# A change to a kernel

A Trainium2 kernel in raw Bass. Each change is traced through the code before it is run; then its result is given, and at the end why.

## The inputs

From the reference program:

~~~python
kernel_name = 'mk_prb_d4_jaxref_r8_2caa55'
~~~

The reference program's inputs, by name, type and shape:

~~~text
L0_attn_x: float32 [1, 2048, 128]
L0_attn_ln_g: float32 [128]
L0_attn_ln_b: float32 [128]
L0_attn_W_in: float32 [128, 512]
L0_attn_conv_w: float32 [256, 4]
L0_attn_conv_b: float32 [256]
L0_attn_W_x: float32 [256, 40]
L0_attn_W_dt: float32 [8, 256]
L0_attn_b_dt: float32 [256]
L0_attn_A_log: float32 [256, 16]
L0_attn_Dskip: float32 [256]
L0_attn_W_out: float32 [256, 128]
L0_ffn_w_gate: float32 [352, 128]
L0_ffn_w_up: float32 [352, 128]
L0_ffn_w_down: float32 [128, 352]
L1_attn_Wq: float32 [128, 128]
L1_attn_bq: float32 [128]
L1_attn_Wk: float32 [128, 128]
L1_attn_bk: float32 [128]
L1_attn_Wv: float32 [128, 128]
L1_attn_bv: float32 [128]
L1_attn_Wa: float32 [128, 1]
L1_attn_ba: float32 [1]
L1_attn_Wb: float32 [128, 1]
L1_attn_bb: float32 [1]
L1_attn_Wg: float32 [128, 128]
L1_attn_bg: float32 [128]
L1_attn_Wo: float32 [128, 128]
L1_attn_bo: float32 [128]
L1_ffn_router_w: float32 [8, 128]
L1_ffn_W1: float32 [8, 128, 512]
L1_ffn_b1: float32 [8, 512]
L1_ffn_W2: float32 [8, 512, 128]
L1_ffn_b2: float32 [8, 128]
L2_attn_Wq: float32 [128, 128]
L2_attn_bq: float32 [128]
L2_attn_Wk: float32 [128, 128]
L2_attn_bk: float32 [128]
L2_attn_Wv: float32 [128, 128]
L2_attn_bv: float32 [128]
L2_ffn_w_gate: int32 [384, 128]
L2_ffn_w_up: int32 [384, 128]
L2_ffn_w_down: int32 [128, 384]
L3_attn_Wq: float32 [128, 128]
L3_attn_bq: float32 [128]
L3_attn_Wk: float32 [128, 128]
L3_attn_bk: float32 [128]
L3_attn_Wv: float32 [128, 128]
L3_attn_bv: float32 [128]
L3_attn_Wo: float32 [128, 128]
L3_attn_bo: float32 [128]
L3_attn_m: float32 [16]
L3_ffn_w_gate: int32 [384, 128]
L3_ffn_w_up: int32 [384, 128]
L3_ffn_w_down: int32 [128, 384]
~~~

## The kernel

This version passes the check below. Parts that the changes do not touch are left out, as marked.

~~~python
import numpy as np
import concourse.bass as bass
from concourse import mybir
from contextlib import ExitStack
F32 = mybir.dt.float32
BF16 = mybir.dt.bfloat16
F32R = mybir.dt.float32r
I32 = mybir.dt.int32
U32 = mybir.dt.uint32
ALU = mybir.AluOpType
ACT = mybir.ActivationFunctionType
AX = mybir.AxisListType
P = 128
T = 2048
TILES = T // P
BLK = 512
NBLK = T // BLK
TPB = BLK // P
# ... lines 19 to 28 left out
    def sb(self, name, shape, dt=F32):
        return self.stack.enter_context(self.nc.sbuf_tensor(f"{self.name}_{name}", shape, dt))
# ... lines 31 to 36 left out
def keep_clock(nc, S, bank, n):
    for _ in range(n):
        nc.tensor.transpose(bank[:, 0:P], S.ident[:, :], S.ident[:, :])
# ... lines 40 to 43 left out
def blk(b):
    return bass.ts(b, BLK)
# ... lines 46 to 49 left out
class FfnWeights:
    def __init__(self, nc, S, W, layers, ph, banks):
        self.nc, self.S, self.W, self.layers, self.banks = nc, S, W, layers, banks
# ... lines 53 to 55 left out
    def sync(self, sp):
        for n, layer in enumerate(self.layers):
            for i, w in enumerate(("w_gate", "w_up")):
                sp.dma_start(self.raw[:, n, i, :, :], self.W[f"L{layer}_ffn_{w}"].rearrange("(f p) d -> p f d", p=P)).then_inc(self.loaded, 16)
            sp.dma_start(self.raw[:, n, 2, :, :], self.W[f"L{layer}_ffn_w_down"].rearrange("p (f d) -> p f d", f=HT)).then_inc(self.loaded, 16)
    def scalar_cast(self, act, n):
        act.wait_ge(self.loaded, 48 * len(self.layers))
        self.nc.scalar.activation(self.wf[:, n // 3, n % 3, :, :], self.raw[:, n // 3, n % 3, :, :], ACT.Copy).then_inc(self.cast, 1)
    def tensor(self, pe, n):
# ... lines 65 to 67 left out
        for f in range(HT):
            last = self.nc.tensor.transpose(self.banks[n % len(self.banks)][:, bass.ts(f, P)], self.wf[:, n // 3, n % 3, f, :], self.S.ident[:, :])
        last.then_inc(self.turned, 1)
    def scalar(self, act, n):
# ... lines 72 to 74 left out
        self.nc.scalar.activation(dst, self.banks[n % len(self.banks)][:, 0:HID], ACT.Copy, scale=1.0 if n % 3 < 2 else QSCALE).then_inc(self.copied, 1)
DI, DS, DC, DR = 256, 16, 4, 8
JT = DI // P
FF0 = 352
FT0 = 3
Q16 = 16
FP4_MAGIC = 1.5 * 2.0 ** 22
# ... lines 82 to 87 stand in the diff
    for i, make in enumerate((
            lambda: nc.vector.tensor_reduce(amax, src, AX.X, ALU.max, apply_absolute_value=True),
            lambda: nc.vector.tensor_scalar(scale, amax, 1.0 / 6.0, 1e-12, ALU.mult, ALU.max),
            lambda: nc.vector.reciprocal(inv, scale),
# ... lines 92 to 96 left out
def fp4_round(nc, pool, tmp, steps, ready, n):
# ... lines 98 to 102 left out
    nc.gpsimd.tensor_tensor(a, a, scale.unsqueeze(2).broadcast_to(list(a.shape)), ALU.mult).then_inc(ready, 1)
def layer0_phases(nc, S, W):
    with Phase(nc, "l0") as big:
        XM = big.sb("XM", [P, DC - 1 + T + 13])
        UC = big.sb("UC", [P, JT, T])
# ... lines 108 to 119 stand in the diff
        negA = big.sb("negA", [P, JT, DS])
        diagD = big.sb("diagD", [P, JT, P])
        wraw = big.sb("wraw", [P, 9 * P])
        wgT = big.sb("wgT", [P, 2, FF0])
        wdT = big.sb("wdT", [P, FT0, P])
# ... lines 125 to 129 left out
        bc_rows = nc.dram_tensor("bc_rows", (2 * DS, T), F32, kind="Internal").ap()
        third = cols[:, 8:9]
        xqT = UC[:, 0, :]
        zeroed, ln_loaded, cw_loaded, win_loaded, proj_loaded, ffn_loaded, rest_loaded = (
            big.sem(n) for n in ("zeroed", "ln_loaded", "cw_loaded", "win_loaded", "proj_loaded", "ffn_loaded", "rest_loaded"))
        RING, CRING, HRING = 5, 3, 4
# ... lines 136 to 138 left out
        KIND = "DPDPTGGTGGTGTGTG" + "TGTGTGTGTTGTGTTG" + 2 * "TGTGTTGTGTGTTGTG"
        LAST = STEPS - 1
        number = lambda n: KIND[:n].count(KIND[n])
        by_pe = [n for n in range(STEPS) if KIND[n] in "TG"]
        turns = lambda n: sum(m < n for m in by_pe)
        BC = DR + DS
        GROUP = [slice(0, TPB), slice(TPB, TILES)]
        with Phase(nc, "l0s") as ph:
            W2, SHIFT = JT * BLK, 16
            HW = BLK + 4 * SHIFT
            PADS = (STEPS - 1) // RING * SHIFT
            SPOT = JT * HW
            HCS = PADS + RING * SPOT
            ring = ph.sb("ring", [P, HCS + CRING * W2])
            pair = lambda at: ring[:, at:at + W2].rearrange("p (j t) -> p j t", j=JT)
            def h(n):
                at = PADS + n % RING * SPOT - n // RING * SHIFT
                return ring[:, at:at + SPOT].rearrange("p (j t) -> p j t", j=JT)[:, :, 0:BLK]
            hc = [pair(HCS + i * W2) for i in range(CRING)]
            c_rest = ph.sb("c_rest", [P, T + 16])
            b_all = ph.sb("b_all", [P, HRING * BLK + 16])
            c_wide = [v[:, 2 + at:2 + at + 2 * BLK].rearrange("p (s t) -> p s t", s=2)
                      for v in (c_rest, S.XF) for at in (0, 2 * BLK)]
            b_wide = [b_all[:, 2 + i * BLK:2 + (i + 1) * BLK] for i in range(HRING)]
            q_of = [pair(PADS), pair(PADS + SPOT)] + [S.OUTF[:, i * W2:(i + 1) * W2].rearrange("p (j t) -> p j t", j=JT) for i in range(2)]
            ln_of = [pair(PADS + 2 * SPOT), hc[1]] + [DTU[:, :, blk(b)] for b in (2, 3)]
# ... lines 165 to 167 left out
            bT = wins[:, :, :].rearrange("p k d -> p (k d)")[:, 0:TILES * BC].rearrange("p (n c) -> p n c", c=BC)
# ... lines 169 to 178 left out
            stats = ph.sb("stats", [P, TILES, 6])
            mv = ph.sb("mv", [P, TILES, 2])
            sd, rstd, v2, sd2, g2, shift2 = (ph.sb(n, [P, TILES]) for n in ("sd", "rstd", "v2", "sd2", "g2", "shift2"))
# ... lines 182 to 187 left out
            (u_done, u_ready, z_done, z_ready, dbc_done, dbc_ready, dt_done, abs_ready, max_ready, ex_ready, q_ready, ln_ready, series, softened,
             dt_ready, dtu_ready, expd, negA_ready, diagD_ready) = (
                ph.sem(n) for n in ("u_done", "u_ready", "z_done", "z_ready", "dbc_done", "dbc_ready", "dt_done", "abs_ready", "max_ready",
                                    "ex_ready", "q_ready", "ln_ready", "series", "softened", "dt_ready", "dtu_ready", "expd", "negA_ready", "diagD_ready"))
            bc_stored = [ph.sem(f"bc_stored{b}") for b in range(NBLK)]
            decay = lambda n, j: S.bank[2 * (n % 2) + j]
            bank_b, bank_t, bank_y = S.bank[4], S.bank[5], S.bank[6:8]
            y_of = lambda k, j: bank_y[k // 2][:, (k % 2 * JT + j) * P:(k % 2 * JT + j + 1) * P]
            b_spread, bu_dve, bu_pool, decay_ready, h_ready, hc_ready, y_added, gated = (
                ph.sem(n) for n in ("b_spread", "bu_dve", "bu_pool", "decay_ready", "h_ready", "hc_ready", "y_added", "gated"))
            gate_turned, gate_kept, rows_turned, rows_kept = (ph.sem(n) for n in ("gate_turned", "gate_kept", "rows_turned", "rows_kept"))
            last_ready, b_turned, b_kept, dtu_turned, dtu_kept, dtu_late, weighted, diag_ready, bu_turned = (
                ph.sem(n) for n in ("last_ready", "b_turned", "b_kept", "dtu_turned", "dtu_kept", "dtu_late", "weighted", "diag_ready", "bu_turned"))
# ... lines 201 to 206 stand in the diff
                @block.sync
# ... lines 208 to 219 stand in the diff
                            if KIND[n] == "P":
                                i = number(n)
                                if i >= HRING:
                                    sp.wait_ge(bu_pool, i - HRING + 1)
                                sp.dma_start(b_wide[i % HRING], bc_rows[n % DS:n % DS + 1, block_of(n)].broadcast_to([P, BLK])).then_inc(b_loaded[i % HRING], 16)
                    col = lambda w, j: W["L0_attn_" + w][j * P:(j + 1) * P].rearrange("(p a) -> p a", a=1)
                    sp.dma_start(cw[0:1, :], W["L0_attn_conv_w"].rearrange("(a d) k -> a (d k)", a=1)).then_inc(cw_loaded, 16)
                    sp.dma_start(win[:, :], W["L0_attn_W_in"]).then_inc(win_loaded, 16)
                    for i, w in enumerate(("ln_g", "ln_b")):
                        sp.dma_start(cols[:, i:i + 1], col(w, 0)).then_inc(ln_loaded, 16)
                    for i, w in enumerate(("conv_b", "b_dt")):
# ... lines 231 to 237 stand in the diff
                        sp.dma_start(wraw[:, 3 * i * P:(3 * i + 2) * P].rearrange("p (f d) -> p f d", f=2),
                                     src[0:2 * P, :].rearrange("(f p) d -> p f d", p=P)).then_inc(ffn_loaded, 16)
                        sp.dma_start(wraw[0:FF0 - 2 * P, (3 * i + 2) * P:(3 * i + 3) * P], src[2 * P:FF0, :]).then_inc(ffn_loaded, 16)
                    sp.dma_start(down, W["L0_ffn_w_down"]).then_inc(ffn_loaded, 16)
# ... lines 242 to 254 left out
                def _(pe):
                    def turn(b):
# ... lines 257 to 259 left out
                        for k in range(TPB):
                            last = nc.tensor.transpose(S.bank[5][:, bass.ts(k, P)], S.TMPT[:, b * TPB + k, :], S.ident[:, :])
# ... lines 262 to 273 left out
                    def gate_in(b):
                        for i in range(2):
                            if b:
                                pe.wait_ge(z_ready, 2 * (b - 1) + i + 1)
                            for k in range(2):
                                at = DC - 1 + b * BLK + (2 * i + k) * P
                                last = nc.tensor.matmul(S.bank[2 + i][:, k * DI:(k + 1) * DI], XM[:, at:at + P], win[:, DI:2 * DI],
                                                        start=True, stop=True)
# ... lines 282 to 299 stand in the diff
                            pe.wait_ge(xm_ready, NBLK)
                        else:
                            pe.wait_ge(w_copied, i)
                        for f in range(FT0):
                            n = min(P, FF0 - f * P)
                            if i < 2:
                                last = nc.tensor.transpose(S.bank[5][:, f * P:f * P + P], wraw[:, (3 * i + f) * P:(3 * i + f + 1) * P], S.ident[:, :])
                            else:
# ... lines 308 to 326 stand in the diff
                        else:
                            pe.wait_ge(dtu_late, b - 1)
                        if i:
                            pe.wait_ge(bu_dve, KIND[:b * DS or DS // 2].count("D"))
# ... lines 331 to 336 left out
                        bank = bank_b if i else bank_t
                        for k in range(2):
                            for j in range(JT):
                                at = b * BLK + (2 * i + k) * P
                                last = nc.tensor.transpose(bank[:, (k * JT + j) * P:(k * JT + j + 1) * P], DTU[:, j, at:at + P], S.ident[:, :])
                        last.then_inc(dtu_turned, 1)
                    def turn_input(n):
                        i = number(n)
                        pe.wait_ge(weighted, i + 1)
                        for j in range(JT):
                            pe.wait_ge(h_ready, JT * (n - 2) + j + 1)
                            for k in range(TPB):
                                last = nc.tensor.transpose(decay(n, j)[:, bass.ts(k, P)], buT[i % 2][:, k, j * P:(j + 1) * P], S.ident[:, :])
                            last.then_inc(bu_turned, 1)
                    def spread_input(n):
                        i = number(n)
# ... lines 353 to 360 left out
                    def add_y(n):
                        if n % DS == 0:
                            if n:
                                pe.wait_ge(gated, n // DS)
                            else:
                                pe.wait_ge(max_ready, JT * NBLK)
                                pe.wait_ge(diagD_ready, 1)
                            for k in range(TPB):
                                for j in range(JT):
                                    at = n // DS * BLK + k * P
                                    nc.tensor.matmul(y_of(k, j), UC[:, j, at:at + P], diagD[:, j, :], start=(k % 2 == 0 and j == 0), stop=False)
# ... lines 372 to 375 left out
                        for k in range(TPB):
                            for j in range(JT):
                                last = nc.tensor.matmul(y_of(k, j), hc[n % CRING][:, j, bass.ts(k, P)], S.ident[:, :],
                                                        start=False, stop=(n % DS == DS - 1 and k % 2 == 1 and j == JT - 1), is_transpose=True)
                        last.then_inc(y_added, 1)
                    def turn_gated(b, i):
# ... lines 382 to 385 left out
                        for k in range(2):
                            for j in range(JT):
                                last = nc.tensor.transpose(bank_t[:, (2 * j + k) * P:(2 * j + k + 1) * P],
# ... lines 389 to 426 left out
                    for n in range(STEPS + 1):
                        if n + 2 < STEPS and KIND[n + 2] == "T":
# ... lines 429 to 436 left out
                        if n and (n < DS or n % DS != 1):
                            if n > DS and n % DS == 2:
                                add_y(n - 2)
                            if n == STEPS - 1:
                                pe.wait_ge(rows_kept, NBLK - 1)
                                keep_clock(nc, S, bank_t, 14)
# ... lines 443 to 448 left out
                    keep_clock(nc, S, bank_t, 9)
                @block.scalar
                def _(act):
                    def deviations(i):
                        rows = GROUP[i]
                        act.wait_ge(moments_ready, i + 1)
                        nc.scalar.activation(sd[:, rows], mv[:, rows, 1], ACT.Sqrt, bias=S.eps[:, 0:1]).then_inc(sd_ready, 1)
                        act.wait_ge(v2_ready, i + 1)
                        nc.scalar.activation(sd2[:, rows], v2[:, rows], ACT.Sqrt, bias=S.eps[:, 0:1]).then_inc(sd2_ready, 1)
# ... lines 458 to 465 left out
                        if b == 0:
                            act.wait_ge(ln_loaded, 32)
                        nc.scalar.activation(XM[:, DC - 1 + b * BLK:DC - 1 + (b + 1) * BLK], S.bank[5][:, :], ACT.Identity,
                                             bias=b_col, scale=g_col).then_inc(xm_ready, 1)
# ... lines 470 to 476 stand in the diff
                            act.wait_ge(z_done, 2 * b + i + 1)
# ... lines 478 to 487 stand in the diff
                        nc.scalar.activation(DTU[:, :, blk(b)], DTU[:, :, blk(b)], ACT.Exp, scale=-1.0).then_inc(ex_ready, 1)
                    def square(b):
                        act.wait_ge(ex_ready, b + 1)
                        act.wait_ge(zeroed, 4)
                        nc.scalar.activation(q_of[b], DTU[:, :, blk(b)], ACT.Square, bias=third[:, 0:1], scale=3.0 ** -0.5).then_inc(q_ready, 1)
                    def logarithm(b):
# ... lines 494 to 496 left out
                        nc.scalar.activation(ln_of[b], DTU[:, :, blk(b)], ACT.Ln, bias=S.one_col[:, 0:1]).then_inc(ln_ready, 1)
                    def keep_weight(i):
                        act.wait_ge(w_turned, i + 1)
                        if i < 2:
                            nc.scalar.activation(wgT[:, i, :], S.bank[5][:, 0:FF0], ACT.Copy).then_inc(w_copied, 1)
                        else:
                            nc.scalar.activation(wdT[:, 0:2, :], S.bank[5][:, 0:2 * P].rearrange("p (f d) -> p f d", f=2), ACT.Copy)
                            nc.scalar.activation(wdT[0:96, 2, :], S.bank[5][0:96, 2 * P:3 * P], ACT.Copy).then_inc(w_copied, 1)
                    def forget(n, j):
# ... lines 506 to 508 left out
                                act.wait_ge(h_ready, JT * by_pe[i - 2] + j + 1)
                        elif n >= 2:
                            act.wait_ge(h_ready, JT * (n - 2) + j + 1)
                        if n % DS == 0 and j == 0:
                            act.wait_ge(dt_ready, n // DS + 1)
# ... lines 514 to 520 stand in the diff
                            act.wait_ge(dt_ready, 3)
                        elif b:
                            act.wait_ge(bu_turned, JT * turns((b - 1) * DS))
                        for i in range(2):
                            act.wait_ge(dtu_turned, 2 * b + i + 1)
                            nc.scalar.activation(dtuT[b % 2][:, 2 * i:2 * i + 2, :], (bank_b if i else bank_t)[:, :].rearrange("p (k c) -> p k c", k=2),
                                                 ACT.Copy).then_inc(dtu_kept, 1)
                    def weight(n):
                        i = number(n)
                        if i >= 2:
                            act.wait_ge(bu_turned, JT * (turns([m for m in by_pe if KIND[m] == "T"][i - 2]) + 1))
                        act.wait_ge(b_kept, 1)
                        act.wait_ge(dtu_kept, 2 * (n // DS + 1))
                        for k in range(TPB):
                            last = nc.scalar.activation(buT[i % 2][:, k, :], dtuT[n // DS % 2][:, k, :], ACT.Identity,
                                                        scale=bT[:, n // DS * TPB + k, DR + n % DS:DR + n % DS + 1])
                        last.then_inc(weighted, 1)
                    def keep_gated(b, i):
                        act.wait_ge(gate_turned, 2 * b + i + 1)
                        at = b * BLK + i * 2 * P
                        nc.scalar.activation(DTU[:, :, at:at + 2 * P], bank_t[:, :].rearrange("p (j c) -> p j c", j=JT), ACT.Copy).then_inc(gate_kept, 1)
                    def keep_rows(b):
                        act.wait_ge(rows_turned, b + 1)
                        nc.scalar.activation(xqT[:, blk(b)], bank_t[:, :], ACT.Copy).then_inc(rows_kept, 1)
# ... lines 545 to 571 left out
                    nc.scalar.activation(negA[:, :, :], alog[:, :, :], ACT.Copy, scale=-1.0).then_inc(negA_ready, 1)
# ... lines 573 to 617 left out
                def _(pool):
                    def keep_norm(b):
                        pool.wait_ge(normed, b + 1)
                        pool.wait_ge(normed2, b + 1)
                        rows = slice(b * TPB, (b + 1) * TPB)
# ... lines 623 to 626 left out
                    def scaled_u(b):
                        pool.wait_ge(dt_ready, b + 1)
                        nc.gpsimd.tensor_tensor(DTU[:, :, blk(b)], DT[:, :, blk(b)], UC[:, :, blk(b)], ALU.mult).then_inc(dtu_ready, 1)
                    def input_of(n):
# ... lines 631 to 640 left out
                        nc.gpsimd.tensor_tensor(h(n)[:, :, :], DTU[:, :, block_of(n)], wide(b_wide[i % HRING]), ALU.mult).then_inc(bu_pool, 1)
# ... lines 642 to 650 left out
                    def diagonal(n):
# ... lines 652 to 657 left out
                        row = bT[:, n // DS * TPB:(n // DS + 1) * TPB, DR + n % DS:DR + n % DS + 1]
# ... lines 659 to 672 left out
                    nc.gpsimd.tensor_tensor(w3, wa, tw[1].unsqueeze(2).broadcast_to(list(wa.shape)), ALU.mult).then_inc(wq_ready, 1)
# ... lines 674 to 691 left out
                def _(dve):
# ... lines 693 to 704 left out
                    def second_variance(i):
                        rows = GROUP[i]
                        dve.wait_ge(sd_ready, i + 1)
                        nc.vector.reciprocal(rstd[:, rows], sd[:, rows]).then_inc(norm_steps, 1)
                        dve.wait_ge(norm_steps, 4 * i + 1)
                        nc.vector.tensor_tensor(v2[:, rows], mv[:, rows, 1], rstd[:, rows], ALU.mult).then_inc(norm_steps, 1)
                        dve.wait_ge(norm_steps, 4 * i + 2)
                        nc.vector.tensor_tensor(v2[:, rows], v2[:, rows], rstd[:, rows], ALU.mult).then_inc(v2_ready, 1)
                    def second_gain(i):
                        rows = GROUP[i]
                        dve.wait_ge(sd2_ready, i + 1)
                        nc.vector.reciprocal(g2[:, rows], sd2[:, rows]).then_inc(norm_steps, 1)
                        dve.wait_ge(norm_steps, 4 * i + 3)
                        nc.vector.tensor_tensor(g2[:, rows], g2[:, rows], rstd[:, rows], ALU.mult).then_inc(norm_steps, 1)
                        dve.wait_ge(norm_steps, 4 * i + 4)
                        nc.vector.scalar_tensor_tensor(shift2[:, rows], mv[:, rows, 0], -1.0, g2[:, rows], ALU.mult, ALU.mult).then_inc(gains_ready, 1)
# ... lines 721 to 731 left out
                    def positive(b):
                        for j in range(JT):
                            dve.wait_ge(abs_ready, JT * b + j + 1)
                            nc.vector.tensor_scalar(DT[:, j, blk(b)], S.bank[6 + j][:, :], b_dt[j], 0.0, ALU.add, ALU.max).then_inc(max_ready, 1)
                    def power_series(b):
                        dve.wait_ge(q_ready, b + 1)
                        nc.vector.scalar_tensor_tensor(q_of[b], q_of[b], 13.0 / 16.0, DTU[:, :, blk(b)], ALU.add, ALU.mult).then_inc(series, 1)
# ... lines 739 to 742 left out
                    def add_soft(b):
                        dve.wait_ge(softened, b + 1)
                        dve.wait_ge(max_ready, JT * (b + 1))
                        nc.vector.tensor_tensor(DT[:, :, blk(b)], DT[:, :, blk(b)], q_of[b], ALU.add).then_inc(dt_ready, 1)
                    def scaled_u(b):
# ... lines 748 to 754 stand in the diff
                            dve.wait_ge(dtu_late, n // DS - 1)
                        if n >= RING:
                            dve.wait_ge(hc_ready, n - RING + 1)
                        nc.vector.tensor_tensor(h(n)[:, :, :], DTU[:, :, block_of(n)], wide(bank_b[:, :]), ALU.mult).then_inc(bu_dve, 1)
                    def scan(n, j):
                        i = number(n)
# ... lines 761 to 811 left out
                    for j in range(JT):
                        last = nc.vector.tensor_scalar(diagD[:, j, :], S.ident[:, :], dskip[j], None, ALU.mult)
# ... lines 814 to 845 left out
        with Phase(nc, "l0f") as ph:
            UT = 2
            NU, UW, SETS = TILES // UT, UT * P, 3
# ... lines 849 to 872 left out
            with ph.block() as block:
# ... lines 874 to 877 left out
                def _(dve):
# ... lines 879 to 884 left out
                    def scales(u):
# ... lines 886 to 899 left out
                        for k in range(UT):
                            t = u * UT + k
                            nc.vector.scalar_tensor_tensor(ha[i][:, k, :, :], blocks(up_bank(t)[:, 0:FF0]), FP4_NUDGE,
                                                           inv[i][:, k, :].unsqueeze(2).broadcast_to([P, NQ, Q16]), ALU.mult, ALU.mult).then_inc(a_ready, 1)
# ... lines 904 to 914 left out
                def _(pool):
                    for u in range(NU):
# ... lines 917 to 923 left out
                        nc.gpsimd.tensor_tensor(a, a, scale[i][:, :, :].unsqueeze(3).broadcast_to([P, UT, NQ, Q16]), ALU.mult).then_inc(hq_ready, 1)
                @block.tensor
                def _(pe):
# ... lines 927 to 937 left out
                    def turn(u):
# ... lines 939 to 944 left out
                        for f in range(FT0):
# ... lines 946 to 949 left out
                            for k in range(UT):
                                at = f % 2 * UW + k * P
# ... lines 952 to 984 left out
                def _(act):
# ... lines 986 to 995 left out
                    def store(u):
                        act.wait_ge(out_done, u + 1)
                        nc.scalar.activation(S.OUTF[:, unit(u)], out_cols, ACT.Copy).then_inc(out_ready, 1)
                    def keep(u):
# ... lines 1000 to 1003 left out
                        nc.scalar.activation(hqT[u % 2][0:FF0 - 2 * P, 2, :], bank_co[0:FF0 - 2 * P, 0:UW], ACT.Copy).then_inc(hqT_ready, 1)
                    def keep_last():
                        for i in range(2):
                            act.wait_ge(last_turned, i + 1)
                            at = (NBLK - 1) * BLK + i * 2 * P
                            nc.scalar.activation(DTU[:, :, at:at + 2 * P], (bank_co if i else bank_ab)[:, :].rearrange("p (j c) -> p j c", j=JT),
                                                 ACT.Copy).then_inc(last_kept, 1)
# ... lines 1011 to 1034 left out
NE, FFE = 8, 512
FE = FFE // P
CAP = -(-T * 5 // (NE * 4))
# ... lines 1038 to 1065 left out
def layer1_phases(nc, S, W):
    with Phase(nc, "l1") as big:
# ... lines 1068 to 1070 left out
        row = lambda w: w.rearrange("(a p) -> a p", a=1)
        with Phase(nc, "l1at") as att:
# ... lines 1073 to 1088 left out
            with Phase(nc, "l1m") as ph:
                flat = lambda a: a.rearrange("p k d -> p (k d)")
                wall = E.wall[:, :, :, :].rearrange("p e i f -> p (e i f)")
                at = 0
# ... lines 1093 to 1124 left out
                number, first = (ph.sb(n, [P, CH, NE]) for n in ("number", "first"))
                ohb = ph.sb("ohb", [P, CH, NE], BF16)
                LEAST = 2.0 ** -60
                before = ph.sb("before", [P, P])
                zero = ExpertZero(nc, S, E, ph, hid, S.bank[4:6], S.bank[6])
                bank_b, bank_g, bank_gt, bank_pt, bank_r = (S.bank[i] for i in (7, 2, 3, 5, 7))
# ... lines 1131 to 1138 left out
                (b_turned, b_ready, ab_ready, ey_ready, squared, summed, ln_ready, lss_ready, la_steps, la_ready, rn_ready, beta_ready, g_done, g_ready,
                 dif_ready, g_turned, gT_ready, e_ready, bg_ready, k_ready, kb_ready, kd_ready, v_ready, kbg_ready) = (
                    ph.sem(n) for n in ("b_turned", "b_ready", "ab_ready", "ey_ready", "squared", "summed", "ln_ready", "lss_ready", "la_steps", "la_ready",
# ... lines 1142 to 1159 left out
                with ph.block() as block:
                    @block.sync
                    def _(sp):
# ... lines 1163 to 1167 left out
                        for n, c, width in cols:
                            sp.dma_start(brow[0:1, c:c + width], row(W["L1_attn_b" + n])).then_inc(brow_loaded, 16)
# ... lines 1170 to 1175 left out
                        sp.dma_start(E.b2[:, :, :], W["L1_ffn_b2"].unsqueeze(0).broadcast_to([P, NE, P])).then_inc(E.zero_loaded, 16)
                        sp.dma_start(KD[:, 0, :], row(W["L1_attn_bo"]).broadcast_to([P, P])).then_inc(E.zero_loaded, 16)
                        for h in range(HEADS):
                            sp.dma_start(S.mwide[h * HD:(h + 1) * HD, 0:1], row(W["L3_attn_m"])[:, h:h + 1].broadcast_to([HD, 1])).then_inc(m_loaded, 16)
# ... lines 1180 to 1205 left out
                    def _(pool):
# ... lines 1207 to 1244 left out
                        nc.gpsimd.tensor_tensor(E.b2[:, :, :], E.b2[:, :, :], KD[:, 0:1, :].broadcast_to([P, NE, P]), ALU.add).then_inc(E.b2_ready, 1)
                        pool.wait_ge(E.b2_ready, 1)
                        def unit_keys(q):
                            rows = quads(q)
                            nc.gpsimd.tensor_tensor(K[:, rows, :], K[:, rows, :], rn[:, rows].unsqueeze(2).broadcast_to([P, TPB, P]), ALU.mult).then_inc(k_ready, 1)
                        def weighted_keys(q):
                            rows = quads(q)
# ... lines 1252 to 1254 left out
                            nc.gpsimd.tensor_tensor(kb[q % 2].rearrange("p (k d) -> p k d", k=TPB), K[:, rows, :],
                                                    beta[:, rows].unsqueeze(2).broadcast_to([P, TPB, P]), ALU.mult).then_inc(kb_ready, 1)
# ... lines 1257 to 1289 left out
                    def _(pe):
# ... lines 1291 to 1335 left out
                        nc.tensor.transpose(S.bank[7][:, 0:NE], rw, S.ident[0:NE, 0:NE]).then_inc(rw_turned, 1)
# ... lines 1337 to 1354 left out
                        nc.tensor.transpose(bank_b[:, 0:NE * FE], brows, S.ident[0:NE * FE, 0:NE * FE]).then_inc(b_turned, 1)
# ... lines 1356 to 1378 left out
                        nc.tensor.transpose(bank_pt[0:CH, 0:P], prob[:, :], S.ident[:, :]).then_inc(prob_turned, 1)
# ... lines 1380 to 1408 left out
                        nc.tensor.transpose(bank_gt[0:CH, 0:P], g[:, :], S.ident[:, :]).then_inc(g_turned, 1)
# ... lines 1410 to 1457 left out
                    def _(act):
                        def decay(q):
# ... lines 1460 to 1462 left out
                            nc.scalar.activation(KT[q % 2], S.bank[0][:, :], ACT.Copy).then_inc(kt_ready, 1)
                            nc.scalar.activation(KBT[q % 2], S.bank[1][:, :], ACT.Copy).then_inc(kt_ready, 1)
# ... lines 1465 to 1469 left out
                            nc.scalar.activation(EG[:, blk(q)], S.bank[2][:, :], ACT.Exp).then_inc(egr_ready, 1)
# ... lines 1471 to 1476 left out
                        def copy_x(b):
                            act.wait_ge(x_turned, b + 1)
                            nc.scalar.activation(xcols(b), S.bank[4 + b % 2][:, :], ACT.Copy).then_inc(xf_ready, 1)
# ... lines 1480 to 1488 left out
                        def sigmoid(b):
                            act.wait_ge(gate_done, b + 1)
                            nc.scalar.activation(GT[:, blk(b)], S.bank[6 + b % 2][:, :], ACT.Sigmoid, bias=bqg[:, 1:2]).then_inc(gate_ready, 1)
                        def keep_prob(b):
                            act.wait_ge(pr_done, b + 1)
                            nc.scalar.activation(prow[:, blk(b)], S.bank[4 + b % 2][:, :], ACT.Copy).then_inc(prow_ready, 1)
# ... lines 1495 to 1502 left out
                        nc.scalar.activation(probT[0:CH, :], bank_pt[0:CH, 0:P], ACT.Copy).then_inc(probT_ready, 1)
# ... lines 1504 to 1514 left out
                        for b in range(NBLK):
                            act.wait_ge(q_done, b + 1)
                            nc.scalar.activation(QT[:, blk(b)], S.bank[b][:, :], ACT.Identity, bias=bqg[:, 0:1]).then_inc(q_ready, 1)
# ... lines 1518 to 1531 left out
                        nc.scalar.activation(S.fade[:, :], S.msig[:, :], ACT.Exp, scale=-float(np.log(T))).then_inc(fade_ready, 1)
# ... lines 1533 to 1539 left out
                        nc.scalar.activation(gT[0:CH, :], bank_gt[0:CH, 0:P], ACT.Copy).then_inc(gT_ready, 1)
                        nc.scalar.activation(kdf[:, :], dif[:, :], ACT.Exp).then_inc(e_ready, 1)
                        for j in range(CH):
                            if j < NBLK:
                                decay(j)
                            elif j < 2 * NBLK:
# ... lines 1546 to 1548 left out
                                for t in range((j - NBLK) * TPB, (j - NBLK + 1) * TPB):
                                    nc.scalar.activation(KD[:, t, :], K[:, t, :], ACT.Copy, scale=kdf[:, t:t + 1]).then_inc(kd_ready, 1)
                            if 3 <= j < 15:
                                zero.scalar_up(act, j + 1)
                            if 8 <= j < 12:
                                act.wait_ge(beta_ready, 1)
                                for t in range((j - 8) * TPB, (j - 7) * TPB):
                                    nc.scalar.activation(V[:, t, :], V[:, t, :], ACT.Copy, scale=beta[:, t:t + 1]).then_inc(v_ready, 1)
# ... lines 1557 to 1561 left out
                        for l in range(LEVELS):
                            for q in range(NBLK):
                                act.wait_ge(y_done, l * NBLK + q + 1)
                                nc.scalar.activation(flat(Y[:, q, :, :]), S.bank[2 * q][:, :], ACT.Copy).then_inc(y_ready, 1)
                        for q in range(NBLK):
                            act.wait_ge(w_done, q + 1)
                            nc.scalar.activation(flat(NWT[:, quads(q), :]), S.bank[2 * q + 1][:, :], ACT.Copy, scale=-1.0).then_inc(w_ready, 1)
                    @block.vector
                    def _(dve):
# ... lines 1571 to 1676 left out
                        dve.wait_ge(b_turned, 1)
                        nc.vector.tensor_copy(E.b1[:, :], bank_b[:, 0:NE * FE]).then_inc(b_ready, 1)
# ... lines 1679 to 1745 left out
            with Phase(nc, "l1s") as ph:
# ... lines 1747 to 1769 left out
                at = 0
# ... lines 1771 to 1821 left out
                out_bank, bank_t, bank_kv = S.bank[3], S.bank[4:6], S.bank[6]
                weights = lambda b: S.ffn[2 + b // NBLK]
                rows = lambda b: slice(b % NBLK * TPB, (b % NBLK + 1) * TPB)
                tokens = lambda b: range(b % NBLK * TPB, (b % NBLK + 1) * TPB)
                xcols = lambda b: S.XF[:, S.XPAD + b % NBLK * BLK:S.XPAD + (b % NBLK + 1) * BLK]
                with ph.block() as block:
                    @block.sync
                    def _(sp):
# ... lines 1830 to 1834 left out
                        for e in range(1, NE):
                            sp.wait_ge(ys_ready, 2 * e)
                            at = (e - 1) * CAP
                            sp.dma_start(E.gy[at:at + (CT - 1) * P, :].rearrange("(n p) d -> p n d", p=P), ys[:, e - 1, 0:CT - 1, :]).then_inc(E.stored, 16)
                            sp.dma_start(E.gy[at + (CT - 1) * P:at + CAP, :], ys[0:tiles[-1][1], e - 1, CT - 1, :]).then_inc(E.stored, 16)
                        for i, n in enumerate("qkv"):
                            sp.dma_start(wqkv3[:, i, :], W["L3_attn_W" + n]).then_inc(late_loaded, 16)
                            sp.dma_start(bwide[:, bass.ts(i, P)], row(W["L3_attn_b" + n]).broadcast_to([P, P])).then_inc(late_loaded, 16)
                        sp.dma_start(wo3[:, :], W["L3_attn_Wo"]).then_inc(late_loaded, 16)
                        sp.dma_start(bow[:, :], row(W["L3_attn_bo"]).broadcast_to([P, P])).then_inc(late_loaded, 16)
                        for b in range(NBLK):
                            sp.wait_ge(finished, b + 1)
                            sp.dma_start(S.out[:, rows(b), :], S.X[:, rows(b), :]).then_inc(written, 16)
                        sp.wait_ge(written, 16 * NBLK)
                    @block.gpsimd
                    def _(pool):
# ... lines 1851 to 1854 left out
                        def add_rows(b):
                            pool.wait_ge(gathered[b], 16 * TPB)
                            nc.gpsimd.tensor_tensor(S.X[:, rows(b), :], S.X[:, rows(b), :], S.XNT[:, rows(b), :], ALU.add).then_inc(row_added, 1)
# ... lines 1858 to 1863 left out
                        def root(b):
                            pool.wait_ge(moments_ready, b + 1)
                            nc.gpsimd.tensor_scalar(var[:, rows(b)], mv[:, rows(b), 1], LN_EPS, None, ALU.add).then_inc(root_steps, 1)
                            pool.wait_ge(root_steps, b + 1)
                            nc.gpsimd.tensor_tensor(rstd[:, rows(b)], var[:, rows(b)], power[:, :], ALU.pow).then_inc(rstd_ready, 1)
                        def shifts(b):
                            nc.gpsimd.tensor_scalar(less[:, rows(b)], mv[:, rows(b), 0], -1.0, None, ALU.mult).then_inc(shift_steps, 1)
# ... lines 1871 to 2614 left out
class ExpertZero:
    def __init__(self, nc, S, E, ph, hid, up_bank, out_bank):
        self.nc, self.S, self.E, self.hid, self.up_bank, self.out_bank = nc, S, E, hid, up_bank, out_bank
        self.h_done, self.h_ready, self.y_done, self.y_ready = (ph.sem(n) for n in ("zh_done", "zh_ready", "zy_done", "zy_ready"))
    def tensor_up(self, pe, j):
        b, f = divmod(j, FE)
        at = self.S.XPAD + b * BLK
# ... lines 2622 to 2650 left out
    S = Shared()
    Phase.semaphores = []
    with Phase(nc, "all") as ph:
        S.bank = [ph.stack.enter_context(nc.psum_tensor(f"bank{i}", [P, 512], F32)) for i in range(8)]
        S.XPAD = 2
        S.chained = CHAINED
        S.X = ph.sb("X", [P, TILES, P])
        S.XNT = ph.sb("XNT", [P, TILES, P])
        S.TMPT = ph.sb("TMPT", [P, TILES, P])
        S.XF = ph.sb("XF", [P, T + 2 * S.XPAD])
        S.OUTF = ph.sb("OUTF", [P, T])
        S.ident = ph.sb("ident", [P, P])
        S.ones = ph.sb("ones", [P, P])
        S.eps = ph.sb("eps", [P, 1])
        S.one_col = S.ones
        S.ffn = {layer: (ph.sb(f"wguT{layer}", [P, 2, HID], F32R), ph.sb(f"wdT{layer}", [P, HT, P])) for layer in FFN_LAYERS}
        S.slot = ph.sb("slot", [P, TILES], U32)
        S.mask = ph.sb("mask", [P, 3, P], BF16)
        S.mwide, S.msig, S.fade = (ph.sb(n, [P, 1]) for n in ("mwide", "msig", "fade"))
        S.out = out.rearrange("a (n p) d -> p (a n) d", p=P)
        S.gy = nc.dram_tensor("gy", (SLOTS + T, P), F32, kind="Internal").ap()
        S.x_loaded = [ph.sem(f"x_loaded{b}") for b in range(NBLK)]
# ... lines 2673 to 2698 left out
    arrays, W = {}, {}
# ... lines 2700 to 2702 left out
        W[name] = nc.dram_tensor(f"in_{name}", a.shape, mybir.dt.from_np(a.dtype), kind="ExternalInput").ap()
# ... lines 2704 to 2707 left out
~~~

## The check

Each version is built for the chip and then run in the instruction-level simulator with its race detector on. The run must end, and the outputs must be finite and agree with the reference within bounds. A version can fail by a data race, a semaphore race, a deadlock, NaN or inf, wrong values, a read of memory that it has not written, or a refusal by the build. The simulator fills memory that was never written with NaN and refuses most reads of bytes that still belong to an earlier tile.

## Change 1, to the kernel above

~~~diff
--- before.py
+++ after.py
@@ -82,6 +82,7 @@
 FP4_NUDGE = 1.0 - 2.0 ** -22
 FP4_SPACING = 2.0 ** 22 - 1.0
 DT_SMALL = 1.2e-7
+HALF, HBLK = P // 2, BLK // 2
 def fp4_scale(nc, dve, src, tmp, steps, ready, n):
     amax, scale, inv, a, c = tmp
     wide = lambda v: v.unsqueeze(2).broadcast_to(list(src.shape))
@@ -108,12 +109,12 @@
         ZT = big.sb("ZT", [P, TILES * DI])
         DT = big.sb("DT", [P, JT, T])
         DTU = big.sb("DTU", [P, JT, T])
-        DBC = big.sb("DBC", [DR + 2 * DS, T])
+        DBC = big.sb("DBC", [2 * HALF + DR + 2 * DS - HALF, T // 2])
         win = big.sb("win", [P, 2 * DI])
         wins = big.sb("wins", [P, DC, DI])
         cw = big.sb("cw", [1, DI * DC])
         wx = big.sb("wx", [P, JT, DR + 2 * DS])
-        wdt = big.sb("wdt", [DR, DI])
+        wdt = big.sb("wdt", [HALF + DR, DI])
         wout = big.sb("wout", [P, JT, P])
         cols = big.sb("cols", [P, 16])
         alog = big.sb("alog", [P, JT, DS])
@@ -201,6 +202,8 @@
             b_loaded = [ph.sem(f"b_loaded{i}") for i in range(HRING)]
             c_loaded = [ph.sem(f"c_loaded{i}") for i in range(HRING)]
             block_of = lambda n: blk(n // DS)
+            half = lambda b, g: slice(b * BLK + g * HBLK, b * BLK + (g + 1) * HBLK)
+            dbc = lambda g, rows, b: DBC[g * HALF:g * HALF + rows, bass.ts(b, HBLK)]
             zy = lambda b, i: ZT[:, (JT * b + i) * BLK:(JT * b + i + 1) * BLK]
             wide = lambda c: c.unsqueeze(1).broadcast_to([P, JT, BLK])
             with ph.block() as block:
@@ -208,12 +211,13 @@
                 def _(sp):
                     def store(b):
                         sp.wait_ge(dbc_ready, b + 1)
-                        sp.dma_start(bc_rows[:, blk(b)], DBC[DR:DR + 2 * DS, blk(b)]).then_inc(bc_stored[b], 16)
+                        for g in range(2):
+                            sp.dma_start(bc_rows[:, half(b, g)], DBC[g * HALF + DR:g * HALF + DR + 2 * DS, bass.ts(b, HBLK)]).then_inc(bc_stored[b], 16)
                     def fetch(p):
                         if p >= HRING:
                             sp.wait_ge(hc_ready, 2 * (p - HRING) + 2)
                         if 2 * p % DS == 0:
-                            sp.wait_ge(bc_stored[2 * p // DS], 16)
+                            sp.wait_ge(bc_stored[2 * p // DS], 32)
                         s, at = DS + 2 * p % DS, p % HRING
                         sp.dma_start(c_wide[at], bc_rows[s:s + 2, block_of(2 * p)].unsqueeze(0).broadcast_to([P, 2, BLK])).then_inc(c_loaded[at], 16)
                         for n in (2 * p, 2 * p + 1):
@@ -231,7 +235,8 @@
                         for j in range(JT):
                             sp.dma_start(cols[:, 2 + 2 * i + j:3 + 2 * i + j], col(w, j)).then_inc(proj_loaded, 16)
                     sp.dma_start(wx[:, :, :], W["L0_attn_W_x"].rearrange("(j p) c -> p j c", p=P)).then_inc(proj_loaded, 16)
-                    sp.dma_start(wdt[:, :], W["L0_attn_W_dt"]).then_inc(proj_loaded, 16)
+                    for g in range(2):
+                        sp.dma_start(wdt[g * HALF:g * HALF + DR, :], W["L0_attn_W_dt"]).then_inc(proj_loaded, 16)
                     sp.wait_ge(zeroed, 2)
                     for i, w in enumerate(("w_gate", "w_up")):
                         src = W["L0_ffn_" + w]
@@ -282,18 +287,23 @@
                             last.then_inc(z_done, 1)
                     def project(b):
                         pe.wait_ge(u_ready, JT * (b + 1))
-                        pe.wait_ge(proj_loaded, 96)
+                        pe.wait_ge(proj_loaded, 112)
                         if b:
                             pe.wait_ge(dbc_ready, b)
                         for j in range(JT):
-                            last = nc.tensor.matmul(S.bank[4][0:DR + 2 * DS, :], wx[:, j, :], UC[:, j, blk(b)], start=(j == 0), stop=(j == JT - 1))
+                            for g in range(2):
+                                last = nc.tensor.matmul(S.bank[4][g * HALF:g * HALF + DR + 2 * DS, 0:HBLK], wx[:, j, :], UC[:, j, half(b, g)],
+                                                        start=(j == 0), stop=(j == JT - 1))
                         last.then_inc(dbc_done, 1)
                     def step_size(b):
                         pe.wait_ge(dbc_ready, b + 1)
-                        for j in range(JT):
-                            if b:
-                                pe.wait_ge(max_ready, JT * (b - 1) + j + 1)
-                            nc.tensor.matmul(S.bank[6 + j][:, :], wdt[:, j * P:(j + 1) * P], DBC[0:DR, blk(b)], start=True, stop=True).then_inc(dt_done, 1)
+                        if b:
+                            pe.wait_ge(max_ready, JT * b)
+                        for i, (j, g) in enumerate(((0, 0), (1, 1), (0, 1), (1, 0))):
+                            if i >= 2:
+                                pe.wait_ge(dt_done, 2 * JT * b + i - 1)
+                            nc.tensor.matmul(S.bank[6 + j][:, g * HBLK:(g + 1) * HBLK], wdt[g * HALF:g * HALF + DR, j * P:(j + 1) * P], dbc(g, DR, b),
+                                             start=True, stop=True).then_inc(dt_done, 1)
                     def turn_weight(i):
                         pe.wait_ge(wq_ready, 1)
                         if i == 0:
@@ -308,19 +318,30 @@
                                 last = nc.tensor.transpose(S.bank[5][0:n, f * P:(f + 1) * P], down[:, f * P:f * P + n], S.ident[:, :])
                         last.then_inc(w_turned, 1)
                     def spread(n):
-                        row = S.ident[0:DR + 2 * DS, DR + n % DS:DR + n % DS + 1].broadcast_to([DR + 2 * DS, P])
                         if n == 0:
                             pe.wait_ge(dbc_ready, NBLK)
                         else:
                             pe.wait_ge(bu_dve, number(n))
                         if n >= DS:
                             pe.wait_ge(dtu_kept, 2 * (n // DS + 1))
-                        nc.tensor.matmul(bank_b[:, :], row, DBC[:, block_of(n)], start=True, stop=True).then_inc(b_spread, 1)
+                        for g in range(2):
+                            if g:
+                                pe.wait_ge(b_spread, 2 * number(n) + 1)
+                            at = g * HALF
+                            row = S.ident[at:at + DR + 2 * DS, at + DR + n % DS:at + DR + n % DS + 1].broadcast_to([DR + 2 * DS, P])
+                            nc.tensor.matmul(bank_b[:, g * HBLK:(g + 1) * HBLK], row, dbc(g, DR + 2 * DS, n // DS), start=True, stop=True).then_inc(b_spread, 1)
                     def turn_b():
                         pe.wait_ge(w_copied, 3)
-                        for t in range(TILES):
-                            last = nc.tensor.transpose(bank_t[:, t * BC:(t + 1) * BC], DBC[0:BC, bass.ts(t, P)], S.ident[0:BC, 0:BC])
-                        last.then_inc(b_turned, 1)
+                        for g in range(2):
+                            if g:
+                                pe.wait_ge(b_turned, 1)
+                            at = g * HALF
+                            for b in range(NBLK):
+                                for k in range(2):
+                                    t = b * TPB + 2 * g + k
+                                    last = nc.tensor.transpose(bank_t[:, t * BC:(t + 1) * BC], DBC[at:at + BC, b * HBLK + k * P:b * HBLK + (k + 1) * P],
+                                                               S.ident[at:at + BC, at:at + BC])
+                            last.then_inc(b_turned, 1)
                     def turn_dtu(b, i):
                         if b < 2:
                             pe.wait_ge(dtu_ready, b + 1)
@@ -470,7 +491,7 @@
                     def silu_u(b, j):
                         act.wait_ge(u_done, JT * b + j + 1)
                         if b == 0 and j == 0:
-                            act.wait_ge(proj_loaded, 96)
+                            act.wait_ge(proj_loaded, 112)
                         nc.scalar.activation(UC[:, j, blk(b)], S.bank[j][:, :], ACT.Silu, bias=conv_b[j]).then_inc(u_ready, 1)
                     def silu_z(b):
                         for i in range(2):
@@ -478,10 +499,12 @@
                             nc.scalar.activation(zy(b, i), S.bank[2 + i][:, :], ACT.Silu).then_inc(z_ready, 1)
                     def keep_dbc(b):
                         act.wait_ge(dbc_done, b + 1)
-                        nc.scalar.activation(DBC[:, blk(b)], S.bank[4][0:DR + 2 * DS, :], ACT.Copy).then_inc(dbc_ready, 1)
+                        for g in range(2):
+                            last = nc.scalar.activation(dbc(g, DR + 2 * DS, b), S.bank[4][g * HALF:g * HALF + DR + 2 * DS, 0:HBLK], ACT.Copy)
+                        last.then_inc(dbc_ready, 1)
                     def magnitude(b):
                         for j in range(JT):
-                            act.wait_ge(dt_done, JT * b + j + 1)
+                            act.wait_ge(dt_done, 2 * JT * b + JT + j + 1)
                             nc.scalar.activation(DTU[:, j, blk(b)], S.bank[6 + j][:, :], ACT.Abs, bias=b_dt[j]).then_inc(abs_ready, 1)
                     def exponent(b):
                         act.wait_ge(abs_ready, JT * (b + 1))
@@ -514,7 +537,7 @@
                         dst = kept[turns(n) % 2][:, j, :] if KIND[n] in "TG" else decay(n, j)[:, :]
                         nc.scalar.activation(dst, DT[:, j, block_of(n)], ACT.Exp, scale=negA[:, j, n % DS:n % DS + 1]).then_inc(decay_ready, 1)
                     def keep_b():
-                        act.wait_ge(b_turned, 1)
+                        act.wait_ge(b_turned, 2)
                         nc.scalar.activation(bT, bank_t[:, 0:TILES * BC].rearrange("p (n c) -> p n c", c=BC), ACT.Copy).then_inc(b_kept, 1)
                     def keep_dtu(b):
                         if b == 1:
@@ -748,7 +771,7 @@
                         dve.wait_ge(dt_ready, b + 1)
                         nc.vector.tensor_tensor(DTU[:, :, blk(b)], DT[:, :, blk(b)], UC[:, :, blk(b)], ALU.mult).then_inc(dtu_late, 1)
                     def input_of(n):
-                        dve.wait_ge(b_spread, number(n) + 1)
+                        dve.wait_ge(b_spread, 2 * number(n) + 2)
                         if n // DS < 2:
                             dve.wait_ge(dtu_ready, n // DS + 1)
                         else:
~~~

### Trace

1. Hunks in diff order.
 - New constants `HALF` = 64 and `HBLK` = 256.
 - `DBC` goes from [40, 2048] to [2*64+8+32-64, 1024] = [104, 1024]. `wdt` goes from [8, 256] to [72, 256].
 - New lambdas `half` (token range) and `dbc` (partitions g*64, columns b*256).
 - `store` issues two DMAs per block on `bc_stored[b]`, and `fetch` waits for 32.
 - `wdt` is loaded twice on `proj_loaded`, with waits of 112 in `project` and `silu_u`.
 - `project` writes bank 4 at partitions 0:40 and 64:104, columns 0:256.
 - `step_size` issues four matmuls into banks 6 and 7 with `dt_done`.
 - `spread` issues two matmuls into bank 4 with `b_spread`, and `turn_b` has two groups in bank 5 with `b_turned`.
 - `keep_dbc` issues two activations. Waits change in `magnitude`, `keep_b` and the DVE's `input_of`.

2. Layout. Token b*512 + g*256 + c goes to partition g*64 + r, column b*256 + c. The last block is b=3, columns 768..1023, within 1024. The highest partition is 64+40-1 = 103, within 104. Partitions 40..63 are never written, so the question is whether anything reads them. The printed readers take `g * HALF:g * HALF + rows` with rows at most 40, `at:at + BC` with BC=24, or g*64+8 to g*64+40. None enters 40..63. Space per partition falls by 4096 bytes for `DBC`, so no space sum is needed.

3. `proj_loaded`. `conv_b` and `b_dt` with two j each give 4 DMAs, `wx` gives 1 and `wdt` now gives 2: 7*16 = 112. Both printed waits ask for the full total, so no partial completion can meet them. Rows 8..63 of `wdt` stay unwritten, while `wdt[g * HALF:g * HALF + DR, ...]` reads 0..7 and 64..71 only.

4. `project(b)`. The order is (j0,g0), (j0,g1), (j1,g0), (j1,g1). K is 128, M is 40, and outputs start at partitions 0 and 64, so the column tiles are 0 and 64 and each 40-wide output fits a 64-wide tile. Does the start of g1 clear g0's partial sum in the same bank? The Trainium skill's PSUM page limits the zero region to the quadrants written. Partitions 0:40 touch quadrants 0 and 1, and 64:104 touch quadrants 2 and 3. The two accumulations are disjoint. May the two tiles write one bank at once? That page permits different column tiles and forbids different row tiles; both matmuls here use all the rows. The increment sits on (j1,g1), and matmuls complete in program order, so it covers the other three. Reuse for b+1 is held by `pe.wait_ge(dbc_ready, b)`.

5. `keep_dbc(b)`. Two ScalarE copies, partitions 0:40 and 64:104, keep source and destination on the same partitions with fp32 operands. Only the second increments. Could the first still be writing when `dbc_ready` rises? ScalarE's queue is strict FIFO, the two instructions are adjacent on one engine, and neither reads the other's output. The increment remains one per block, so `dbc_ready` thresholds b, b+1 and NBLK keep their meaning.

6. `store(b)` and `fetch(p)`. Sources are partitions 8:40 and 72:104, columns b*256 onward, and destinations are 256 tokens each in `bc_rows`. With b=1 the destinations are tokens 512..767 and 768..1023, which match the layout. Two DMAs in flight share `bc_stored[b]`, where a partial threshold would be unsafe; the wait is for all 32. The B-row DMAs in the "P" steps come after the wait.

7. `step_size(b)`. The lhsT is `wdt` at 0 or 64 and the rhs is `dbc(g, DR, b)` at the same start, with K=8, M=128, N=256. These are different row tiles, so a same-bank overlap would be a collision. For b=0:
 - i=0 writes bank 6 from rows 0. i=1 writes bank 7 from rows 64. The banks differ.
 - i=2 writes bank 6 from rows 64 after `dt_done` >= 1, which is i=0 finished.
 - i=3 writes bank 7 from rows 0 after `dt_done` >= 2, which is i=1 finished.
 
 For b=3 the waits are 13 and 14 on a base of 12, the same pairing. Across blocks, i=0 waits `max_ready` >= 2b. Each of those comes from `positive`, which itself waits on `abs_ready`, so ACT and DVE have both left banks 6 and 7.

8. Readers of those banks. `magnitude` j=0 waits 4b+3, and bank 6 is complete after i=0 and i=2. j=1 waits 4b+4, and bank 7 is complete after i=3. While ACT reads bank 6, only i=3 can be running, in bank 7. The second start flag in a bank clears bits, not data, and nothing accumulates there. The next use of banks 6 and 7 is `add_y(0)`, behind `max_ready` = 8.

9. `spread(n)`, called for "D" steps as `number(n)` and `bu_dve` suggest; KIND has D at n=0 and n=2. For g=1 the stationary operand is `ident[64:104, 72+n%16]` broadcast, whose one lies at partition 72+n, the B row of the second half. K=40 starting at 64 fits a 64-row tile. Both halves write bank 4 from different row tiles. For n=0 the second waits `b_spread` >= 1, and for n=2 (number 1) it waits 3 after counts 1, 2, 3. DVE waits 2 and then 4, so the whole bank is ready. Before n=0, `dbc_ready` >= 4 clears the old bank 4. Before n=2, `bu_dve` >= 1 proves the first input was read. The later `turn_dtu(b, 1)` also waits on `bu_dve`.

10. `turn_b`. g=0 turns t = 0,1,4,5,...,13 and g=1 turns 2,3,6,7,...,15. For t=6, b=1, g=1, k=0, the source is column 256 at partition 64, which is token 768 = 6*128. The identity block [64:88, 64:88] is a proper identity. The 16*24 = 384 columns fit bank 5. The two row tiles share the bank, and `pe.wait_ge(b_turned, 1)` separates them. `keep_b` waits 2. Entry is behind `w_copied` >= 3. The waits before the following bank 5 writer are partly in left-out lines 331 to 336, which this change does not alter.

11. Semaphore thresholds. `dt_done`, `b_spread` and `b_turned` are incremented by PE alone in program order, so each threshold names one set of completions. PE's waits on its own counts concern matmuls already issued earlier, so no cycle arises. The added `max_ready` wait at j=0 asks for 2b rather than 2b-1, and both come from block b-1, whose `dt_done` increments are all issued before.

12. Weighing. No fault was found in the printed lines. The residual risk is a left-out user of `DBC` or of a doubled semaphore, about which nothing can be claimed. The riskiest new access is the second row tile's write into an already written bank, in `step_size`, `spread` and `turn_b`. `pe.wait_ge(dt_done, 2 * JT * b + i - 1)` and its counterparts on `b_spread` and `b_turned` close it. The forecast is that the version passes.

Verdict before the run: it passes the check (chance of passing: 88 in 100).

### Result

The version passed the check. It also gave the right result on a Trainium2 chip.

## Why change 1 passed

A near version failed with a data race:

~~~text
PsumBankConflict: PSUM bank conflict (core 0): PE WRITE(bank6) and the earlier PE WRITE(bank6) both use PSUM bank 6, partitions 0-31, and nothing orders them: the earlier instruction is PE instruction #35 and engine PE is only synchronized with PE instructions through #26. PSUM collision: two Tensor Engine matmuls from different row tiles (stationary operands at SBUF partitions 0 and 64, tiling mode 32x128) write the same PSUM bank quadrant (partitions 0-127 and 0-127) without ordering. The PE array runs different row tiles of one tiling mode concurrently; on trn2 this is NRT error 1004 (PSUM_COLLISION) at 4 or more fp32 columns per matmul and silently wrong sums at 1-2 columns.
[cut]
~~~

From that version to this one:

~~~diff
--- before.py
+++ after.py
@@ -300,8 +300,9 @@
                         if b:
                             pe.wait_ge(max_ready, JT * b)
-                        for j, g in ((0, 0), (1, 1), (0, 1), (1, 0)):
-                            last = nc.tensor.matmul(S.bank[6 + j][:, g * HBLK:(g + 1) * HBLK], wdt[g * HALF:g * HALF + DR, j * P:(j + 1) * P], dbc(g, DR, b),
-                                                    start=True, stop=True)
-                        last.then_inc(dt_done, JT)
+                        for i, (j, g) in enumerate(((0, 0), (1, 1), (0, 1), (1, 0))):
+                            if i >= 2:
+                                pe.wait_ge(dt_done, 2 * JT * b + i - 1)
+                            nc.tensor.matmul(S.bank[6 + j][:, g * HBLK:(g + 1) * HBLK], wdt[g * HALF:g * HALF + DR, j * P:(j + 1) * P], dbc(g, DR, b),
+                                             start=True, stop=True).then_inc(dt_done, 1)
                     def turn_weight(i):
                         pe.wait_ge(wq_ready, 1)
@@ -504,5 +505,5 @@
                     def magnitude(b):
                         for j in range(JT):
-                            act.wait_ge(dt_done, JT * b + j + 1)
+                            act.wait_ge(dt_done, 2 * JT * b + JT + j + 1)
                             nc.scalar.activation(DTU[:, j, blk(b)], S.bank[6 + j][:, :], ACT.Abs, bias=b_dt[j]).then_inc(abs_ready, 1)
                     def exponent(b):
~~~

The easiest place to break is `step_size`. Its weights and `DBC` rows now start at partition 0 or 64, so the two halves of one output bank come from different row tiles.

Bank 6 receives (j0, g0) and then (j0, g1); bank 7 receives (j1, g1) and then (j1, g0). Disjoint columns do not help. The Trainium skill's page on PSUM forbids two row tiles in one bank at once and leaves the ordering to software, and the message applies the same rule.

`pe.wait_ge(dt_done, 2 * JT * b + i - 1)` supplies the order. In block 0, the third matmul waits for count 1, the first one's completion, and the fourth waits for count 2. In block 3 the values are 13 and 14. `magnitude` waits for 4b+3 and 4b+4, so each bank is complete when read.

The near version issued the same order with one `last.then_inc(dt_done, JT)` and no wait between the matmuls. Its message names two PE writes to bank 6, with stationary operands at partitions 0 and 64. Those are likely (0, 0) and (0, 1) of one block. Alternating the banks alone put one matmul between them but did not order them. The same guard stands in `spread` on `b_spread` and in `turn_b` on `b_turned`. `project` needs none: its operands use all 128 rows, and only the column tiles differ.

The trace in hindsight. The forecast was right. Step 7 decided it: it put the pairs in banks 6 and 7, named the different row tiles and recounted the waits 1, 2, 13 and 14. Steps 9 and 10 did the same for banks 4 and 5. Step 9 inferred from names that `spread` is called for "D" steps; steps 8 and 10 rested partly on left-out lines for the next users of banks 5, 6 and 7. The pass settles in the checker that those callers raise no fault, and the chip run gave the right result.

To carry over. When a change splits a contraction onto operands at partitions 0 and 64, list every pair of matmuls from different row tiles that write one PSUM bank, disjoint columns included. Find a completion wait or an explicit drain between each pair of one tiling mode that shares a bank quadrant; issue order or an intervening matmul in another bank is not enough.
